# A change to a kernel

A Trainium2 kernel in raw Bass. Each change is traced through the code before it is run; then its result is given, and at the end why.

## The inputs

From the reference program:

~~~python
kernel_name = 'mk_xattn_ffn_d2_seqx_r4_875f87'
~~~

The reference program's inputs, by name, type and shape:

~~~text
x: float32 [8, 256, 256]
ctx_1024: float32 [8, 256, 256]
mask_BxSxS2_bf0: bool [8, 256, 256]
L0_xattn_Wq: float32 [256, 256]
L0_xattn_Wk: float32 [256, 256]
L0_xattn_Wv: float32 [256, 256]
L0_xattn_Wout: float32 [256, 256]
L0_xattn_b_out: float32 [256]
L0_ffn_Wg: float32 [256, 16]
L0_ffn_bg: float32 [16]
L0_ffn_bias: float32 [16]
L0_ffn_W1: float32 [16, 256, 512]
L0_ffn_b1: float32 [16, 512]
L0_ffn_W2: float32 [16, 512, 256]
L0_ffn_b2: float32 [16, 256]
L1_xattn_Wq: float32 [256, 256]
L1_xattn_bq: float32 [256]
L1_xattn_Wk: float32 [256, 256]
L1_xattn_bk: float32 [256]
L1_xattn_Wv: float32 [256, 256]
L1_xattn_bv: float32 [256]
L1_xattn_Wo: float32 [256, 256]
L1_xattn_bo: float32 [256]
L1_ffn_ln_g: float32 [256]
L1_ffn_ln_b: float32 [256]
L1_ffn_Wr: float32 [256, 7]
L1_ffn_W1: float32 [7, 256, 1024]
L1_ffn_W3: float32 [7, 256, 1024]
L1_ffn_W2: float32 [7, 1024, 256]
L1_ffn_W1s: float32 [256, 1024]
L1_ffn_W3s: float32 [256, 1024]
L1_ffn_W2s: float32 [1024, 256]
~~~

## The kernel

This version passes the check below. Parts that the changes do not touch are left out, as marked.

~~~python
from contextlib import ExitStack, contextmanager
import numpy as np
import concourse.bass as bass
from concourse import mybir
F32 = mybir.dt.float32
F32R = mybir.dt.float32r
BF16 = mybir.dt.bfloat16
I32 = mybir.dt.int32
U32 = mybir.dt.uint32
U8 = mybir.dt.uint8
ALU = mybir.AluOpType
ACT = mybir.ActivationFunctionType
AX = mybir.AxisListType
P = 128
B, S, D = 8, 256, 256
T = B * S
NT = T // P
TPB = S // P
DC = D // P
H = 16
DK = D // H
# ... lines 22 to 24 left out
STACK_Q = (0, 0, 0, 1, 1, 2)
STACK_K = (0, 1, 2, 0, 1, 0)
KS = len(STACK_Q) * DK
G = 4
KT = KS + 2 * G
NG = H // G
ROWS = P // G
# ... lines 32 to 58 left out
def alloc(nc, ctx):
    def sb(name, shape, dt=F32):
        return ctx.enter_context(nc.sbuf_tensor(name, shape, dt))
# ... lines 62 to 68 left out
    m["before"] = sb("before", [P, P], BF16)
    m["minus"] = sb("minus", [P, G, S], BF16)
# ... lines 71 to 90 left out
def load_stack(eng, stack, j, parts_dram, w, n, loaded, only=range(PARTS)):
# ... lines 92 to 98 left out
def free(u):
    return u + 1
def ready(u, n=0):
    return u + 1 + n
def attend_block(nc, m, a, layer, W, parts_dram, vals, fill, ctxT, x=None, masks=None, ye=None, constants=False, ahead=None, router=None):
    causal = masks is not None
    KINDS = (1, 0)
    biased = "bq" in W
    ctx = ExitStack()
    with ctx:
        def sb(name, shape, dt=F32):
            return ctx.enter_context(nc.sbuf_tensor(f"{name}_{layer}", shape, dt))
        signal = ctx.enter_context(signals(nc, m["resting"]))
        def sem(name):
            return signal(f"{name}_{layer}")
        pool_stepped, pool_splits = sem("pool_stepped"), [0]
        measured = sem("measured")
        def sems(name, n=2):
            return [sem(f"{name}{j}") for j in range(n)]
        RING = 2
        if ahead is None:
            wk, wv, wq, wo = (sb(n, [P, DC, D]) for n in ("wk", "wv", "wq", "wo"))
            bo = sb("bo", [P, D])
            cst = sb("cst", [P, 2, DC, S])
        else:
            wk, wv, wq, wo, bo, bias, bvb, cst = (ahead[n] for n in ("wk", "wv", "wq", "wo", "bo", "bias", "bvb", "cst"))
        qs, ks = sb("qs", [KT, 2, H, S], BF16), sb("ks", [KT, 2, H, S], BF16)
        stacks = (qs, ks)
        top_parts = sb("top_parts", [P, 2, TPB, 2, G], BF16)
        probs = sb("probs", [P, 2, G, TPB * S])
        v = sb("v", [P, 2, TPB, H, ROWS])
        o = sb("o", [P, 2, S])
        share = sb("share", [P, 2, TPB, G])
        on = sb("on", [P, 2, TPB, H, DK])
        oT = sb("oT", [P, DC, S])
        stats = sb("stats", [P, TPB, 6])
        mv = sb("mv", [P, TPB, 2])
        row_stats = sb("row_stats", [P, NT + 2 * TPB, 6])
        mean_var = sb("mean_var", [P, NT + 2 * TPB, 2])
        spread = sb("spread", [P, NT])
        bits = sb("bits", [P, NT])
        near = sb("near", [P, NT])
        rstd = sb("rstd", [P, NT])
        offset = sb("offset", [P, NT])
        warm = sb("warm", [P, 1])
        h = sb("h", [P, 2, TPB, D])
        hT = sb("hT", [P, 2, DC, S])
        full = sb("full", [P, 2, len(KINDS), DC, S])
        rest = sb("rest", [P, len(KINDS), DC, S])
        parts = sb("cut", [P, 2, len(KINDS), PARTS, DC, S], BF16)
        if ye is not None:
# ... lines 150 to 156 left out
        ps = ctx.enter_context(nc.psum_tensor(f"att_ps_{layer}", [P, 8, 512], F32))
        SB, TB, OB, MB, XB = 0, 2, 4, 6, 7
# ... lines 159 to 175 left out
        top_ready, top_turned, row_ready = sem("top_ready"), sem("top_turned"), sem("row_ready")
        scoredT, exped, valued, o_ready = sem("scoredT"), sem("exped"), sem("valued"), sem("o_ready")
# ... lines 178 to 181 left out
        AHEAD = 2 * H
# ... lines 183 to 188 left out
        UNITS = [(0, 0, 4), (1, 0, 2), (1, 2, 2)] if causal else [(t, x, 2) for t in range(TPB) for x in (0, 2)]
        NU = len(UNITS)
# ... lines 191 to 195 left out
        def after(at):
            n, j, r, g = at
            return (n, j, r, g + 1) if g + 1 < NG else (n + 1, 1 - j, r + j, 0)
        def prior(at):
            n, j, r, g = at
            return (n, j, r, g - 1) if g else (n - 1, 1 - j, None, NG - 1)
        def group(at):
            return at[0] * NG + at[3]
        def unit_bank(at, u):
            return SB + (at[3] * NU + u) % RING
        def fed(n):
            return not isinstance(n, int) or n + FEED < B
        def normed_ahead(n):
            return not isinstance(n, int) or n + NORM < B
        def batches(eng, batch):
            batch(0, 0, 0, True, False)
            with eng.Fori(0, (B - NORM - 1) // 2) as i:
                batch(2 * i + 1, 1, i, False, False)
                batch(2 * i + 2, 0, i + 1, False, False)
            for n in range(B - NORM, B):
                batch(n, n % 2, n // 2, False, n == B - 1)
        def by_query(at):
            return ps[:, OB + at[3] % 2, S:2 * S].rearrange("p (t x r) -> p t x r", t=TPB, x=G)
        def early(f):
# ... lines 220 to 225 stand in the diff
            if kind in ("all", "out"):
                return not (isinstance(n, int) and n == 0)
            return fed(n)
        def xres_tile(n, t):
            return m["xres"][:, bass.ds(n * TPB + t, 1), :].rearrange("p a d -> p (a d)")
        def split(eng, f, w):
            j, at = f % 2, KINDS.index(w)
            whole, r, pt = full[:, j, at], rest[:, at], parts[:, j, at]
            eng.wait_ge(taken[w], f + 1)
            if f >= 2:
                eng.wait_ge(parts_stored[j], 16 * len(KINDS) * (f // 2))
            first = eng.tensor_copy(pt[:, 0], whole)
            eng.drain()
            eng.tensor_tensor(r, whole, pt[:, 0], ALU.subtract)
            eng.drain()
            second = eng.tensor_copy(pt[:, 1], r)
            eng.drain()
            third = eng.tensor_tensor(pt[:, 2], r, pt[:, 1], ALU.subtract)
            if f == 0 and w == 0:
                first.then_inc(piece_ready, 1)
                second.then_inc(piece_ready, 1)
            third.then_inc(parts_ready[w], 1)
# ... lines 248 to 274 left out
        def root(eng, f, n):
            def of(ap, lo=f * TPB):
                return ap[:, lo:lo + n * TPB]
# ... lines 278 to 301 left out
        def _(sp):
# ... lines 303 to 336 left out
            def first_queries():
# ... lines 338 to 341 left out
                for part in range(PARTS):
                    sp.wait_ge(pieces_stored[part], 16)
                    load_stack(sp, qs, 0, parts_dram, 0, 0, stacks_loaded[0], (part,))
# ... lines 345 to 358 left out
            for f in range(FEED, B):
# ... lines 360 to 362 left out
                sp.wait_ge(scoredT, (f + 1) * H)
# ... lines 364 to 372 left out
        def _(pool):
# ... lines 374 to 385 left out
            def values(n):
                pool.wait_ge(v_taken, n + 1)
                if n >= 2:
                    pool.wait_ge(valued, (n - 1) * NG + 2)
                for t in range(TPB):
                    to = v[:, n % 2, t, :, 0:DK]
                    if biased:
                        last = pool.tensor_tensor(to, vals[:, n * TPB + t], bvb[:].rearrange("p (h d) -> p h d", h=H), ALU.add)
# ... lines 394 to 396 left out
            def join_bias(f):
                pool.wait_ge(h_ready, f + 1)
                xt = m["xres"][:, f * TPB:(f + 1) * TPB]
                pool.tensor_tensor(xt, xt, bo[:].unsqueeze(1).to_broadcast([P, TPB, D]), ALU.add).then_inc(bo_joined, 1)
# ... lines 401 to 403 left out
            if constants:
# ... lines 405 to 409 left out
                for part in range(2):
                    pool.drain()
                    last = pool.affine_select(out=m["minus"][:], in_=m["minus"][:], compare_op=ALU.not_equal, fill=-1.0,
                                              base=-(KS + part * G), pattern=[[-1, G], [0, S]], channel_multiplier=1)
# ... lines 414 to 452 left out
            for n in range(B):
# ... lines 454 to 461 left out
                if fed(n):
                    if ye is not None:
                        split_stepwise(pool, f, 1)
                    else:
                        split(pool, f, 1)
# ... lines 467 to 470 left out
                if fed(n):
                    split(pool, f, 0)
# ... lines 473 to 481 left out
        def _(dve):
# ... lines 483 to 495 left out
            def reduce(at, u):
                qt, x0, heads = UNITS[u]
                dve.wait_ge(scored, ready(group(at) * NU + u))
                src = ps[:, unit_bank(at, u), :].rearrange("p (h k) -> p h k", h=heads)[:, :, 0:keys(qt)]
                dve.tensor_reduce(tops_at(at[3])[:, qt, x0:x0 + heads], src, AX.X, ALU.max).then_inc(reduced, 1)
            def tops(at):
                g = at[3]
                tp, pt = tops_at(g), top_parts[:, g % 2]
                floor = FLOOR if causal else -3e38
                dve.drain()
                dve.tensor_scalar(pt[:, :, 0], tp, floor, None, ALU.max)
                dve.drain()
                dve.scalar_tensor_tensor(out=pt[:, :, 1], in0=tp, scalar=floor, in1=pt[:, :, 0], op0=ALU.max, op1=ALU.subtract).then_inc(top_ready, 1)
            def normalize(at):
                n, j, r, g = at
                dve.wait_ge(o_turned, ready(group(at)))
# ... lines 512 to 519 left out
                dve.tensor_tensor(on[:, j, :, g * G:(g + 1) * G, :], by_query(at)[:, :, :, 0:DK],
                                  dst.unsqueeze(3).to_broadcast([P, TPB, G, DK]), ALU.mult).then_inc(normed, 1)
            def residual(n):
                dve.wait_ge(bo_joined, n + 1)
                dve.wait_ge(out_made, n + 1)
                xt = m["xres"][:, bass.ds(n * TPB, TPB), :]
                dve.tensor_tensor(xt, xt, ps[:, XB, :].rearrange("p (t d) -> p t d", t=TPB), ALU.add).then_inc(out_taken, 1)
            def statistics(n, t):
                dve.bn_stats(stats[:, t, :], xres_tile(n, t))
            def aggregate(n):
                dve.drain()
                for t in range(TPB):
                    dve.bn_aggr(mv[:, t, :], stats[:, t, :])
                dve.drain()
                moved = dve.tensor_copy(m["mv"][:, bass.ds(n * TPB, TPB), :], mv[:])
                if isinstance(n, int) and n == B - 2:
                    moved.then_inc(measured, 1)
            def set_keys(j):
                for g in range(NG):
                    last = dve.tensor_copy(ks[KS:KT, j, g * G:(g + 1) * G, :], m["minus"][KS:KT])
                last.then_inc(keys_set, 1)
            def batch(n, j, r, first, last):
                f = n + NORM
# ... lines 543 to 555 stand in the diff
                                dve.drain()
                            combine(f, t, c)
                        if g == 1 and gathered and u < TPB:
                            if u == 0:
                                dve.drain()
                            moments(f, u, (1 - j,))
                        if g in (0, 1) and first and ye is None:
                            if g == 0 and u == 0:
                                dve.wait_ge(x_loaded[2], 16)
                            for i in range(2 * (g * NU + u), min(2 * (g * NU + u + 1), (B - NORM) * TPB)):
                                moments(NORM + i // TPB, i % TPB)
                        if g == 3 and u == 0 and not first:
                            residual(n - 1)
                            dve.drain()
# ... lines 570 to 576 stand in the diff
                        set_keys(1)
                    if g == 1 and gathered:
                        dve.drain()
                        averages(f, (1 - j,)).then_inc(spread_ready, 1)
                    if g == 1 and first and ye is None:
                        dve.drain()
                        for i in range(NORM, B):
                            closing = averages(i)
                        closing.then_inc(spread_ready, 1)
                    if g == 3 and not first:
                        aggregate(n - 1)
            def prepare(f, n, k):
                for i in range(f, f + n):
                    if ye is not None:
                        rows_back(dve, i)
                        for c in range(2):
                            if c:
                                dve.drain()
                            for t in range(TPB):
# ... lines 596 to 612 left out
            if ye is not None:
                dve.memset(v[:], 1.0).then_inc(v_cleared, 1)
                set_keys(0)
                set_keys(1)
                split(dve, 0, 1)
                prepare(0, 1, 1)
                split(dve, 1, 1)
                split(dve, 0, 0)
                prepare(1, 1, 2)
                prepare(NORM - 1, 1, 3)
            else:
                prepare(0, 1, 1)
                split(dve, 0, 1)
                prepare(1, NORM - 1, 2)
                split(dve, 0, 0)
                if constants:
                    dve.wait_ge(minus_ready, 1)
                set_keys(0)
                if causal:
# ... lines 632 to 642 stand in the diff
            dve.drain()
            for t in range(TPB):
                statistics(B - 1, t)
            aggregate(B - 1)
        @block.scalar
        def _(act):
            lead(act, exped, RING)
            def norm_rows(f, j, t):
                if t == 0:
                    if ye is not None:
                        act.wait_ge(root_ready, f + 1)
                    elif isinstance(f, int):
                        act.wait_ge(root_ready, (1, 2, 2, 3)[min(f, NORM)])
                    else:
                        act.wait_ge(root_ready, 3)
                    if not (isinstance(f, int) and f < 2):
                        act.wait_ge(h_turned, f - 1)
                i = bass.ds(f * TPB + t, 1)
                last = act.activation(h[:, j, t, :], xres_tile(f, t), ACT.Identity, scale=rstd[:, i], bias=offset[:, i])
                if t == TPB - 1:
                    last.then_inc(h_ready, 1)
            def take_turned(f, j):
# ... lines 665 to 667 left out
                act.activation(hT[:, j].rearrange("p c s -> p (c s)"), ps[:, place(f, OB), :], ACT.Copy).then_inc(hT_ready, 1)
            def take_whole(f, j, w):
                bank, to = place(f, (TB, SB)[w]), full[:, j, KINDS.index(w)]
# ... lines 671 to 676 left out
                else:
                    last = act.activation(to.rearrange("p c s -> p (c s)"), ps[:, bank, :], ACT.Copy)
                last.then_inc(taken[w], 1)
            def take_values(f):
                act.wait_ge(v_made, f + 1)
                act.activation(vals[:, bass.ds(f * TPB, TPB), :, :],
                               ps[:, place(f, OB), :].rearrange("p (t h d) -> p t h d", t=TPB, h=H), ACT.Copy).then_inc(v_taken, 1)
            def take(at):
                g = at[3]
                act.wait_ge(valued, ready(group(at), 2))
                act.wait_ge(normed, free(group(at)))
                act.activation(o[:, g % 2], ps[:, OB + g % 2, 0:S], ACT.Copy).then_inc(o_ready, 1)
            def take_all(n):
                act.wait_ge(all_turned, n + 1)
                act.activation(oT[:].rearrange("p c s -> p (c s)"), ps[:, XB, :], ACT.Copy).then_inc(all_taken, 1)
            def take_unit(n, j, slot):
                kind, f = TAKEN.get(slot), n + FEED
                if kind is None or not comes(n, kind):
                    return
                if kind == "k":
                    take_whole(f, j, 1)
                elif kind == "rows":
                    take_turned(f, j)
                elif kind == "q":
                    take_whole(f, j, 0)
                elif kind == "v":
                    take_values(f)
                elif kind == "all":
                    take_all(n - 1)
# ... lines 706 to 716 stand in the diff
                        take_unit(n, j, slot)
                        act.wait_ge(scoredT, ready(n * H + slot, AHEAD))
# ... lines 719 to 724 stand in the diff
                act.activation(rstd[:, some], spread[:, some], ACT.Sqrt).then_inc(root_made, 1)
            if ye is not None:
                act.wait_ge(ahead["loaded"], ahead["count"])
                act.activation(warm[:], m["ident"][:, 0:1], ACT.Sqrt)
                for f in range(FEED):
                    take_whole(f, f, 1)
                    take_values(f)
            square_root(0, 1, 1)
            for f in range(FEED):
                if ye is None and f:
                    take_whole(f, f, 1)
                for t in range(TPB):
                    norm_rows(f, f, t)
                if ye is None and f == 0:
                    take_whole(f, f, 1)
                take_turned(f, f)
                if f and ye is not None:
                    square_root(NORM - 1, 1, 3)
                    act.activation(warm[:], offset[:, 0:1], ACT.Exp)
                take_whole(f, f, 0)
                if f == 0:
                    square_root(1, 1 if ye is not None else NORM - 1, 2)
                if ye is None:
# ... lines 748 to 753 stand in the diff
        @block.tensor
        def _(pe):
            lead(pe, valued, 2)
            lead(pe, scoredT, AHEAD)
            def turn_rows(f, j):
                pe.wait_ge(h_ready, f + 1)
                for t in range(TPB):
                    for c in range(DC):
                        last = pe.transpose(ps[:, place(f, OB), c * S + t * P:c * S + (t + 1) * P], h[:, j, t, c * P:(c + 1) * P], m["ident"][:])
                last.then_inc(h_turned, 1)
            def make_queries(f, j, dh):
                if dh == 0:
                    pe.wait_ge(hT_ready, f + 1)
                for c in range(DC):
                    last = pe.matmul(ps[:, place(f, TB), dh * S:(dh + 1) * S], wq[:, c, dh * P:(dh + 1) * P], hT[:, j, c, :],
                                     start=c == 0, stop=c == DC - 1)
                if dh == DC - 1:
                    last.then_inc(made[0], 1)
# ... lines 772 to 783 left out
                if t == TPB - 1:
                    last.then_inc(v_made, 1)
            def score(at, u):
                n, j, r, g = at
                qt, x0, heads = UNITS[u]
                if g == 0 and u == 0:
                    pe.wait_ge(stacks_loaded[j], 16 * len(STACK_Q) * 2 * (r + 1))
                    if causal:
                        pe.wait_ge(shut_ready, n + 1)
                pe.wait_ge(reduced, free(group(at) * NU + u))
                for x1 in range(heads):
                    hd = g * G + x0 + x1
                    out = ps[:, unit_bank(at, u), x1 * 512 // heads:x1 * 512 // heads + keys(qt)]
                    last = pe.matmul(out, qs[0:KS, j, hd, qt * P:(qt + 1) * P], ks[0:KS, j, hd, 0:keys(qt)], start=True, stop=not causal)
                    if causal:
                        last = pe.matmul(out, m["identb"][:], closed(n, 0, qt, 0, keys(qt)), start=False, stop=True)
                last.then_inc(scored, 1)
            def closed(n, w, t, lo, hi):
                return shut[:, w, bass.ds(n, 1), t, lo:hi].rearrange("p a k -> p (a k)")
# ... lines 803 to 811 stand in the diff
                n, j, r, g = at
                hd = g * G + x0
                if x0 == 0:
                    pe.wait_ge(row_ready, ready(group(at)))
                if x0 == 0 and g == 0:
                    pe.wait_ge(keys_set, 1 if ye is None and isinstance(n, int) and n == 0 else 2)
                pe.wait_ge(exped, free(n * H + hd))
                col = 0
                for kt in range(TPB):
                    q0 = first_q(kt)
                    out = ps[:, TB + x0 % RING, col:col + S - q0]
                    col += S - q0
                    last = pe.matmul(out, ks[:, j, hd, kt * P:(kt + 1) * P], qs[:, j, hd, q0:S], start=True, stop=not causal)
                    if causal:
                        last = pe.matmul(out, m["identb"][:], closed(n, 1, kt, q0, S), start=False, stop=True)
                last.then_inc(scoredT, 1)
            def value(at):
                n, j, r, g = at
                if g == 0:
                    pe.wait_ge(v_ready, n + 1)
                pe.wait_ge(normed, free(group(at)))
                pe.wait_ge(exped, ready(n * H + g * G + G - 1, RING))
                for kt in range(TPB):
                    q0 = first_q(kt)
                    for x0 in range(G):
                        last = pe.matmul(ps[x0 * ROWS:(x0 + 1) * ROWS, OB + g % 2, q0:S], v[:, j, kt, g * G + x0, :],
                                         probs[:, g % 2, x0, kt * S:kt * S + S - q0], start=kt == 0, stop=kt == TPB - 1,
                                         tile_position=(0, x0 * ROWS))
                last.then_inc(valued, 1)
            def turn_o(at):
                g = at[3]
                pe.wait_ge(o_ready, ready(group(at)))
# ... lines 844 to 846 left out
            def turn_all(n, j):
                pe.wait_ge(normed, ready(n * NG + NG - 1, 2))
# ... lines 849 to 860 left out
            def feed(n, j, r, slot):
                if slot not in SLOTS or not comes(n, SLOTS[slot][0]):
                    return
                kind, half = SLOTS[slot]
                f = n + FEED
                first = isinstance(n, int) and n == 0
                if kind == "k":
                    if half == 0:
                        pe.wait_ge(v_taken, f)
                    make_keys(f, j, r + 1, half)
                elif kind == "rows":
                    pe.wait_ge(taken[1], f + 1)
                    turn_rows(f, j)
                elif kind == "all":
                    if fed(n):
                        pe.wait_ge(hT_ready, f + 1)
                    else:
                        pe.wait_ge(out_taken, n)
                        pe.wait_ge(v_taken, B)
                    turn_all(n - 1, 1 - j)
                elif kind == "q":
                    if half == 0 and not first:
                        pe.wait_ge(all_taken, n)
                    make_queries(f, j, half)
                elif kind == "out":
                    if half == 0 and fed(n):
                        pe.wait_ge(taken[0], f + 1)
                    project(n - 1, half)
                elif kind == "v":
                    if half == 0 and first:
                        pe.wait_ge(taken[0], f + 1)
                    elif half == 0:
                        pe.wait_ge(out_taken, n + 1)
                    make_values(f, j, half)
# ... lines 895 to 924 stand in the diff
            if ahead is None:
                pe.wait_ge(wk_loaded, 16)
            else:
                pe.wait_ge(ahead["loaded"], ahead["count"])
            if ye is not None:
                for f in range(FEED):
                    for c in range(DC):
                        make_keys(f, f, 0, c)
                    for t in range(TPB):
                        make_values(f, f, t)
            for f in range(FEED):
                if ye is None:
                    for c in range(DC):
                        make_keys(f, f, 0, c)
                else:
                    pe.wait_ge(v_taken, f + 1)
                turn_rows(f, f)
                if f and ye is not None:
                    pe.wait_ge(taken[1], FEED)
                    for u in range(RING):
                        score((0, 0, 0, 0), u)
                if f == 0 and ahead is None:
                    pe.wait_ge(wq_loaded, 16)
                for c in range(DC):
                    make_queries(f, f, c)
                if ye is None:
                    if f == 0:
                        pe.wait_ge(wv_loaded, 16)
                    for t in range(TPB):
                        make_values(f, f, t)
            if ye is None:
                for w in KINDS:
                    pe.wait_ge(taken[w], FEED)
            pe.wait_ge(v_taken, FEED)
            if constants:
# ... lines 960 to 965 stand in the diff
            turn_o(ended)
            pe.wait_ge(out_taken, B)
            turn_all(B - 1, 1)
            for t in range(TPB):
                project(B - 1, t)
def route_block(nc, m, layer, E, a, hall, router, shared=None, biases=None, rows=None, W=None, ctxT=None, ahead=None):
    ctx = ExitStack()
    with ctx:
        def sb(name, shape, dt=F32):
            return ctx.enter_context(nc.sbuf_tensor(f"{name}_r{layer}", shape, dt))
        signal = ctx.enter_context(signals(nc, m["resting"]))
        def sem(name):
            return signal(f"{name}_r{layer}")
        def sems(name, n=2):
            return [sem(f"{name}{j}") for j in range(n)]
        capped = layer == 1
        N2 = 2 * NT
        wr, w_loaded = router["wr"], router["loaded"]
        bias = lng = router["table"]
# ... lines 985 to 1014 left out
        ps = ctx.enter_context(nc.psum_tensor(f"route_ps_{layer}", [P, 8, 512], F32))
        TB, LB, RB, CB, WB = 0, 2, 4, 5, 6
        QUARTERS = 1 if capped else 4
        BQ, TQ = B // QUARTERS, NT // QUARTERS
# ... lines 1019 to 1069 left out
        def _(act):
            act.wait_ge(var_ready, 1)
            act.activation(m["rstd"][:, LAST_ROWS], m["rstd"][:, LAST_ROWS], ACT.Sqrt).then_inc(root_ready, 1)
            def take_across(n):
                act.wait_ge(across_made, n + 1)
                act.activation(across[:, n], ps[0:E, WB + n % 2, 0:S], ACT.Copy).then_inc(across_ready, 1)
            for n in range(B):
# ... lines 1077 to 1080 left out
                act.activation(hT[:, j].rearrange("p c s -> p (c s)"), ps[:, TB + j, :], ACT.Copy).then_inc(hT_ready[j], 1)
# ... lines 1082 to 1087 left out
        def _(pe):
            pe.wait_ge(w_loaded, loads)
            def turn(n):
# ... lines 1091 to 1094 left out
                for t in range(TPB):
                    for c in range(DC):
                        last = pe.transpose(ps[:, TB + j, c * S + t * P:c * S + (t + 1) * P], hall[:, n * TPB + t, c * P:(c + 1) * P], m["ident"][:])
                last.then_inc(turned[j], 1)
            ranks = ps[:, RB, 0:N2 * E].rearrange("p (c t e) -> p c t e", c=2, t=NT)
            def rank(q):
                pe.wait_ge(picked, q + 1)
                lo, hi = q * TQ, (q + 1) * TQ
                pe.matmul(ranks[:, :, lo:hi], m["before"][:], pick[:, :, lo:hi], start=q == 0, stop=False, skip_group_check=True)
                for t in range(lo, min(hi, NT - 1)):
                    n = NT - 1 - t
                    pe.matmul(ranks[:, :, t + 1:NT], m["ones"][:], pick[:, :, t].unsqueeze(2).to_broadcast([P, 2, n, E]),
# ... lines 1107 to 1145 left out
            pe.matmul(ranks[:, 1], m["ones"][:], firsts[:].unsqueeze(1).to_broadcast([P, NT, E]),
                      start=False, stop=True, skip_group_check=True).then_inc(ranks_made, 1)
        @block.vector
        def _(dve):
# ... lines 1150 to 1154 left out
            def norm(n):
# ... lines 1156 to 1163 left out
                if capped:
                    dve.drain()
                    dve.tensor_tensor(hn[:, n], hn[:, n], lng[:, 0].unsqueeze(1).to_broadcast([P, TPB, D]), ALU.mult)
                    dve.drain()
                    last = dve.tensor_tensor(hall[:, n * TPB:(n + 1) * TPB], hn[:, n], lng[:, 1].unsqueeze(1).to_broadcast([P, TPB, D]), ALU.add)
# ... lines 1169 to 1171 left out
            def pick_two(q):
                tiles = slice(q * TQ, (q + 1) * TQ)
                def over_tiles(ap):
                    return ap.unsqueeze(1).to_broadcast([P, TQ, E])
                def over_experts(ap):
                    return ap.unsqueeze(2).to_broadcast([P, TQ, E])
# ... lines 1178 to 1211 left out
            def over_all(ap):
                return ap.unsqueeze(1).to_broadcast([P, N2, E])
# ... lines 1214 to 1220 left out
            else:
                dve.wait_ge(totals_made, 1)
                then(dve.tensor_reduce(load[:], ps[:, CB, 0:TQ * E].rearrange("p (t e) -> p e t", t=TQ), AX.X, ALU.add))
                then(dve.tensor_tensor(full[:], load[:].unsqueeze(2).to_broadcast([P, E, NT]), steps[:].unsqueeze(1).to_broadcast([P, E, NT]), ALU.is_gt))
                then(dve.tensor_reduce(nblk[:], full[:], AX.X, ALU.add))
                then(dve.tensor_tensor(cum[:], nblk[:].unsqueeze(1).to_broadcast([P, E, E]), upto[:], ALU.mult))
# ... lines 1227 to 1247 left out
            else:
# ... lines 1249 to 1253 left out
                then(dve.tensor_tensor(past[:], last_blk[:].unsqueeze(1).to_broadcast([P, NB0, E]), blocks[:].unsqueeze(2).to_broadcast([P, NB0, E]), ALU.is_le))
# ... lines 1255 to 1257 left out
def experts0_block(nc, m, a, rows, ye, b1, b2, b_loaded):
    ctx = ExitStack()
    with ctx:
        def sb(name, shape, dt=F32):
            return ctx.enter_context(nc.sbuf_tensor(f"{name}_e0", shape, dt))
# ... lines 1263 to 1281 left out
        ps = ctx.enter_context(nc.psum_tensor("e0_ps", [P, 8, 512], F32))
        XB, HB, YB, OB = 0, 2, 4, 6
# ... lines 1284 to 1301 left out
        def _(sp):
            def load(i, j):
                n = RING * i + j
                e = sp.value_load(m["block_expert"][0:1, bass.ds(n, 1)], min_val=0, max_val=E0 - 1)
                sp.wait_ge(y_made, free(n))
# ... lines 1307 to 1313 left out
        def _(pool):
            pool.wait_ge(owners_ready, 1)
            for n in range(NB0):
                pool.wait_ge(turned, free(n))
                pool.indirect_dma_start(x[:, n % RING], None, rows, bass.IndirectOffsetOnAxis(ap=owner[:, n:n + 1], axis=0)).then_inc(x_loaded[n % RING], 16)
        @block.scalar
        def _(act):
# ... lines 1321 to 1326 left out
            def hide(i, j):
                n = RING * i + j
                e = act.value_load(m["block_expert"][0:1, bass.ds(n, 1)], min_val=0, max_val=E0 - 1)
                act.wait_ge(hid_made, ready(n, MADE))
                act.wait_ge(y_made, free(n) + Y_MADE - 2)
# ... lines 1332 to 1335 left out
            def store(i, j):
                n = RING * i + j
                act.wait_ge(y_ready, ready(n, 2))
# ... lines 1339 to 1352 left out
        def _(dve):
# ... lines 1354 to 1366 left out
            for k in range(0, 2 * NT, MARKS):
                some, t = slice(k, k + MARKS), k % NT
                dve.tensor_tensor(in_block[:, some], m["count"][:, 0:NB0].unsqueeze(1).to_broadcast([P, MARKS, NB0]),
                                  blk[:, some].unsqueeze(2).to_broadcast([P, MARKS, NB0]), ALU.is_equal).then_inc(blocks_marked, 1)
                dve.tensor_tensor(in_lane[:, some], m["count"][:].unsqueeze(1).to_broadcast([P, MARKS, P]),
                                  lane[:, some].unsqueeze(2).to_broadcast([P, MARKS, P]), ALU.is_equal)
                dve.drain()
                dve.tensor_tensor(tokens[:, some, 1], in_block[:, some],
                                  m["tile_of"][:, t:t + MARKS].unsqueeze(2).to_broadcast([P, MARKS, NB0]), ALU.mult).then_inc(tiles_ready, 1)
# ... lines 1376 to 1381 left out
            def take_rows(i, j):
                n = RING * i + j
                dve.wait_ge(turned, ready(n, TURNED))
                dve.wait_ge(hid_made, free(n))
                dve.tensor_copy(xT[:, j % 2].rearrange("p c s -> p (c s)"), ps[:, XB + j % 2, 0:DC * P]).then_inc(xT_ready, 1)
            def take_sums(i, j):
                n = RING * i + j
                e = dve.value_load(m["block_expert"][0:1, bass.ds(n, 1)], min_val=0, max_val=E0 - 1)
                dve.wait_ge(y_made, ready(n, Y_MADE))
# ... lines 1391 to 1404 left out
        def _(pe):
# ... lines 1406 to 1408 left out
            def turn(i, j):
                n = RING * i + j
                pe.wait_ge(x_loaded[j], 16 * (i + 1))
                pe.wait_ge(xT_ready, free(n))
# ... lines 1413 to 1415 left out
            def first(i, j):
                n = RING * i + j
                pe.wait_ge(w_loaded[j], 16 * (i + 1))
                pe.wait_ge(xT_ready, ready(n, 2))
                pe.wait_ge(hid_ready, free(n))
# ... lines 1421 to 1424 left out
            def second(i, j):
                n = RING * i + j
                pe.wait_ge(hid_ready, ready(n, 2))
                pe.wait_ge(y_ready, free(n))
# ... lines 1429 to 1431 left out
            def round_of(i, known):
                for j in range(min(known, RING)):
                    if j + 1 < known:
                        first(*at(i, j + 1))
# ... lines 1436 to 1447 left out
            first(0, 0)
# ... lines 1449 to 1451 left out
def experts1_block(nc, m, a, hall, xe, ye, out, sw, sw_loaded):
    ctx = ExitStack()
    with ctx:
        def sb(name, shape, dt=F32):
            return ctx.enter_context(nc.sbuf_tensor(f"{name}_e1", shape, dt))
# ... lines 1457 to 1474 left out
        ps = ctx.enter_context(nc.psum_tensor("e1_ps", [P, 8, 512], F32))
        AB, BB, YB, XB = 0, 2, 4, 7
# ... lines 1477 to 1528 left out
        def _(sp):
            def load(v, c, row):
                sp.wait_ge(w_cut, free(routed(v, c)))
# ... lines 1532 to 1586 left out
        def _(act):
            primed(act, y_taken[0])
            def shared_high(c):
                act.activation(swp[:, c, 0], sw[:, c], ACT.Copy).then_inc(sw_high, 1)
            def weights_high(v, c):
                act.wait_ge(w_loaded[c % 2], 16 * ((v - FIRST) * (FC1 // 2) + c // 2 + 1))
                act.wait_ge(second_done, (v * FC1 + c) * 2 + 2)
                act.activation(wp[:, c % 2, 0], w[:, c % 2], ACT.Copy).then_inc(w_high, 1)
            act.wait_ge(sw_loaded, 16)
            shared_high(0)
            def rows_high(lot, half):
                act.wait_ge(x_staged, ready(lot.round0 + staged_by(lot, half), 1))
                act.activation(xT[:, 0, :, halves(lot, half)], staged[:, :, halves(lot, half)], ACT.Copy).then_inc(x_high, 1)
            def take_y(lot, bank):
                act.wait_ge(second_done, ready(lot.v * UN + UN - 2 + bank, 4))
                last = act.activation(y[:, 2 * bank:2 * bank + 2].rearrange("p n d -> p (n d)"), ps[:, YB + bank], ACT.Copy)
# ... lines 1603 to 1606 left out
            def body(lot, row, following, previous):
                v = lot.v
                for u in range(UN):
                    k, n = v * UN + u, lot.rows[u % 2]
                    act.wait_ge(first_done, ready(k, 1))
                    act.wait_ge(mixed, free(k))
                    act.activation(act_a[:, u % 2, 0:n], ps[:, AB + u % 2, 0:n], ACT.Silu).then_inc(silu_ready, 1)
                    act.wait_ge(mixed, ready(k, 2))
                    act.wait_ge(second_done, k + 3)
                    act.activation(hidp[:, u % 2, 0, 0:n], hid[:, u % 2, 0:n], ACT.Copy).then_inc(hid_high, 1)
# ... lines 1617 to 1636 left out
        def _(dve):
# ... lines 1638 to 1641 left out
            def shared_rest(c):
                dve.wait_ge(sw_high, ready(c))
                dve.tensor_tensor(swp[:, c, 1], sw[:, c], swp[:, c, 0].bitcast(F32), ALU.subtract).then_inc(sw_cut, 1)
            def weights_rest(v, c):
                dve.wait_ge(w_high, ready(routed(v, c)))
                dve.tensor_tensor(wp[:, c % 2, 1], w[:, c % 2], wp[:, c % 2, 0].bitcast(F32), ALU.subtract).then_inc(w_cut, 1)
            def stage(lot, r):
                dve.wait_ge(x_turned, ready(lot.round0 + r, 1))
                at = lot.first_row[r] if lot.tiles else r * 2 * P
                dve.tensor_copy(staged[:, :, at:at + 2 * P], ps[:, XB, :].rearrange("p (c t) -> p c t", c=DC)).then_inc(x_staged, 1)
            def rows_rest(lot, half):
                dve.drain()
                dve.wait_ge(x_high, ready(lot.v * 2 + half))
                rows = halves(lot, half)
                dve.tensor_tensor(xT[:, 1, :, rows], staged[:, :, rows], xT[:, 0, :, rows].bitcast(F32), ALU.subtract).then_inc(x_cut, 1)
            def shared_joins(lot, lo, hi):
                xt = m["xres"][:, lot.tiles[lo]:lot.tiles[lo] + hi - lo].rearrange("p n d -> p (n d)")
                return dve.tensor_tensor(xt, xt, ps[:, YB + lo // 2:YB + hi // 2].rearrange("p b f -> p (b f)"), ALU.add)
# ... lines 1660 to 1666 left out
            def finish(lot):
                v = lot.v
                if lot.tiles:
                    dve.drain()
                    dve.wait_ge(second_done, ready(v * UN + UN - 2, 4))
                    shared_joins(lot, 0, 2)
                    dve.wait_ge(second_done, ready(v * UN + UN - 1, 4))
                    shared_joins(lot, 2, lot.count).then_inc(y_taken[1], 1)
                else:
                    dve.wait_ge(second_done, ready(v * UN + UN - 1, 4))
# ... lines 1677 to 1685 left out
            def body(lot, row, following, previous):
                v = lot.v
                for u in range(UN):
                    k, n = v * UN + u, lot.rows[u % 2]
                    dve.drain()
                    dve.wait_ge(silu_ready, ready(k))
                    dve.tensor_tensor(hid[:, u % 2, 0:n], act_a[:, u % 2, 0:n], ps[:, BB + u % 2, 0:n], ALU.mult).then_inc(mixed, 1)
                    dve.wait_ge(hid_high, ready(k))
# ... lines 1694 to 1725 left out
        def _(pe):
# ... lines 1727 to 1729 left out
            def turn(lot, r):
# ... lines 1731 to 1736 left out
                pe.wait_ge(x_staged, free(lot.round0 + r))
# ... lines 1738 to 1741 left out
            def first(lot, u):
                v, c, half = lot.v, u // 2, u % 2
                t0, n = lot.first_row[half], lot.rows[half]
                if half == 0 and lot is S0:
                    pe.wait_ge(sw_cut, ready(c))
                elif half == 0 and not lot.tiles:
                    pe.wait_ge(w_cut, ready(routed(v, c), 2))
                if c == 0:
                    pe.wait_ge(x_cut, ready(v * 2 + half))
                pe.wait_ge(mixed, free(v * UN + u))
# ... lines 1752 to 1757 left out
            def second(lot, u):
                v, c, half = lot.v, u // 2, u % 2
                pe.wait_ge(hid_cut, ready(v * UN + u))
# ... lines 1761 to 1774 left out
            def body(lot, row, following, previous):
                for u in range(UN):
                    first(lot, u)
# ... lines 1778 to 1786 left out
def two_layers(nc, a, out):
    with ExitStack() as ctx:
# ... lines 1789 to 1802 left out
        with nc.sbuf_tensor("vals_0", [P, NT, H, DK], F32) as vals:
            attend_block(nc, m, a, 0, W[0], parts[0], vals, (xe1,), a["ctxT"], x=a["x"], masks=a["masks"], constants=True, router=routers[0])
        with ExitStack() as layer, signals(nc, m["resting"]) as signal:
            def sb(scope, name, shape, dt=F32):
                return scope.enter_context(nc.sbuf_tensor(f"{name}_ahead", shape, dt))
# ... lines 1808 to 1817 left out
            with nc.sbuf_tensor("vals_1", [P, NT, H, DK], F32) as vals:
# ... lines 1819 to 1859 left out
~~~

## The check

Each version is built for the chip and then run in the instruction-level simulator with its race detector on. The run must end, and the outputs must be finite and agree with the reference within bounds. A version can fail by a data race, a semaphore race, a deadlock, NaN or inf, wrong values, a read of memory that it has not written, or a refusal by the build. The simulator fills memory that was never written with NaN and refuses most reads of bytes that still belong to an earlier tile.

## Change 1, to the kernel above

~~~diff
--- before.py
+++ after.py
@@ -220,6 +220,8 @@
             return isinstance(f, int) and f < FEED
         def place(f, bank):
             return bank + f if early(f) else XB
+        def turned_tops(lo, hi):
+            return ps[KS:KT, MB, S + lo:S + hi]
         def tops_at(g):
             return ps[:, MB, (g % 2) * TPB * G:(g % 2 + 1) * TPB * G].rearrange("p (t x) -> p t x", t=TPB)
         def comes(n, kind):
@@ -543,13 +545,13 @@
                 gathered = ye is not None and normed_ahead(n)
                 for g in range(NG):
                     at = (n, j, r, g)
-                    more, started = not (last and g == NG - 1), not (first and g == 0)
+                    more, started = not (last and g >= NG - 2), not (first and g == 0)
                     for u in range(NU):
                         if g == 0 and u == 0 and gathered:
                             rows_back(dve, f)
                             dve.wait_ge(root_ready, f - 1)
                         if more:
-                            reduce(after(at), u)
+                            reduce(after(after(at)), u)
                         if g == 0 and gathered:
                             t, c = u % TPB, u // TPB
                             if u == TPB:
@@ -570,7 +572,7 @@
                         if g == 3 and u and not first and u <= TPB:
                             statistics(n - 1, u - 1)
                     if more:
-                        tops(after(at))
+                        tops(after(after(at)))
                     if started:
                         normalize(prior(at))
                     if g == 2 and first and ye is None:
@@ -632,11 +634,12 @@
                     dve.wait_ge(later_ready, 1)
                     close(dve, 0)
                 split(dve, 1, 1)
-            for u in range(NU):
-                reduce((0, 0, 0, 0), u)
-            tops((0, 0, 0, 0))
-            if ye is None:
-                split(dve, 1, 0)
+            for g in range(2):
+                for u in range(NU):
+                    reduce((0, 0, 0, g), u)
+                tops((0, 0, 0, g))
+                if ye is None and g == 0:
+                    split(dve, 1, 0)
             batches(dve, batch)
             normalize((B - 1, 1, None, NG - 1))
             residual(B - 1)
@@ -706,11 +709,6 @@
             def batch(n, j, r, first, last):
                 for g in range(NG):
                     at = (n, j, r, g)
-                    act.wait_ge(top_turned, ready(group(at)))
-                    act.activation(qs[KS:KT, j, g * G:(g + 1) * G, :], ps[KS:KT, TB, 0:S].unsqueeze(1).to_broadcast([2 * G, G, S]),
-                                   ACT.Copy).then_inc(row_ready, 1)
-                    if not (first and g == 0):
-                        take(prior(at))
                     act.wait_ge(valued, free(group(at)))
                     for x0 in range(G):
                         slot = g * G + x0
@@ -719,6 +717,16 @@
                         act.activation(probs[:, g % 2, x0, 0:WIDE], ps[:, TB + x0 % RING, 0:WIDE], ACT.Exp, scale=DK ** -0.5).then_inc(exped, 1)
                         if slot in H_SLOTS and fed(n):
                             norm_rows(n + FEED, j, H_SLOTS.index(slot))
+                        if x0 == 1:
+                            if not (first and g == 0):
+                                take(prior(at))
+                            if not (last and g == NG - 1):
+                                set_rows(after(at))
+            def set_rows(at):
+                n, j, r, g = at
+                act.wait_ge(top_turned, ready(group(at)))
+                act.activation(qs[KS:KT, j, g * G:(g + 1) * G, :], turned_tops(0, S).unsqueeze(1).to_broadcast([2 * G, G, S]),
+                               ACT.Copy).then_inc(row_ready, 1)
             def square_root(f, n, k):
                 some = slice(f * TPB, (f + n) * TPB)
                 act.wait_ge(var_ready, k)
@@ -748,6 +756,7 @@
                     take_values(f)
             if ye is None:
                 act.activation(warm[:], offset[:, 0:1], ACT.Exp)
+            set_rows((0, 0, 0, 0))
             batches(act, batch)
             take((B - 1, 1, None, NG - 1))
             take_all(B - 1)
@@ -803,9 +812,8 @@
             def turn_tops(at):
                 n, j, r, g = at
                 pe.wait_ge(top_ready, ready(group(at)))
-                pe.wait_ge(exped, free(n * H + g * G))
                 for t in range(TPB):
-                    last = pe.matmul(ps[KS:KT, TB, t * P:(t + 1) * P], top_parts[:, g % 2, t].rearrange("p a g -> p (a g)"),
+                    last = pe.matmul(turned_tops(t * P, (t + 1) * P), top_parts[:, g % 2, t].rearrange("p a g -> p (a g)"),
                                      m["identb"][:], start=True, stop=True, tile_position=(0, KS))
                 last.then_inc(top_turned, 1)
             def scoreT(at, x0):
@@ -895,30 +903,31 @@
             def batch(n, j, r, first, last):
                 for g in range(NG):
                     at = (n, j, r, g)
-                    more, started = not (last and g == NG - 1), not (first and g == 0)
+                    more, started = not (last and g >= NG - 2), not (first and g == 0)
                     def score_next(u):
                         if more and u < NU:
-                            score(after(at), u)
+                            score(after(after(at)), u)
                     if first and g == NG - 1 and ahead is None:
                         pe.wait_ge(wo_loaded, 16)
                     score_next(0)
-                    turn_tops(at)
-                    if started:
-                        value(prior(at))
-                    score_next(1)
                     scoreT(at, 0)
                     feed(n, j, r, g * G)
                     if ye is not None and first and g == 0:
                         pe.wait_ge(taken[0], FEED)
                     scoreT(at, 1)
+                    if started:
+                        value(prior(at))
+                    score_next(1)
+                    feed(n, j, r, g * G + 1)
+                    if not (last and g == NG - 1):
+                        turn_tops(after(at))
+                    scoreT(at, 2)
                     score_next(2)
-                    feed(n, j, r, g * G + 1)
+                    feed(n, j, r, g * G + 2)
+                    scoreT(at, 3)
+                    score_next(3)
                     if started:
                         turn_o(prior(at))
-                    scoreT(at, 2)
-                    score_next(3)
-                    feed(n, j, r, g * G + 2)
-                    scoreT(at, 3)
                     feed(n, j, r, g * G + 3)
             if constants:
                 pe.wait_ge(ident_ready, 1)
@@ -960,6 +969,10 @@
                 pe.wait_ge(identb_ready, 1)
             for u in range(0 if ye is None else RING, NU):
                 score((0, 0, 0, 0), u)
+            score((0, 0, 0, 1), 0)
+            turn_tops((0, 0, 0, 0))
+            for u in range(1, NU):
+                score((0, 0, 0, 1), u)
             batches(pe, batch)
             ended = (B - 1, 1, None, NG - 1)
             value(ended)
~~~

### Trace

1. The hunks, in order.
- `turned_tops(lo, hi)`: new view `ps[KS:KT, MB, S+lo:S+hi]`, partitions 96:104, bank MB=6, columns 256:512. `tops_at` uses the same bank, columns 0:16, all partitions.
- Vector `batch`: `more` ends at g>=2 of the last batch; `reduce` and `tops` run for `after(after(at))`. Touches `scored`, `reduced`, `top_ready`, banks SB 0/1, bank 6, `top_parts[:, g%2]`.
- Vector prologue: reduces and tops for groups 0 and 1.
- Scalar `batch`: the row copy becomes `set_rows`, reading `turned_tops`; it and `take(prior)` move behind exp x0=1. Prologue gains `set_rows((0,0,0,0))`. Touches `top_turned`, `row_ready`, `qs[KS:KT]`.
- `turn_tops`: writes bank 6 instead of TB; drops `pe.wait_ge(exped, free(n*H+g*G))`.
- Tensor `batch`: scores two groups ahead, `turn_tops(after(at))`, order changed. Prologue scores group 1 and turns tops of group 0.

2. Counts. Groups are k = n*4+g, 0..31. Scores, reduces and tops: prologue 0 and 1, then k+2 for k=0..29, so 32 groups on each engine. `turn_tops` and `set_rows`: prologue 0, then k+1 for k=0..30, again 32. Wait values `ready(k)` = k+1 match the increment order.

3. The `reduced` wait. `score` waits `reduced >= free(i)` = i+1 for unit i, while `reduce(i)` itself waits `scored >= i+1`. Without an offset the passing code would block at i=0, so `reduced` carries a lead. With RING=2 banks the lead is taken as 2, like `lead(act, exped, RING)`; the line is left out. So score of unit i waits for the real reduce of unit i-2. Bank parity: `at[3]*NU+u` with NU=3 gives 0..11 per batch, alternating across batches as before.

4. Prologue of layer 0 (causal, NU=3, `ye` None). Tensor: units 0,1,2 (group 0), unit 3, `turn_tops(0)`, units 4,5. Vector: reduce 0,1,2, tops(0), `split(dve,1,0)`, reduce 3,4,5, tops(1). Does it block? Unit 3 needs reduce 1; `turn_tops(0)` needs `top_ready >= 1`, given by tops(0) after reduce 2, which needs only unit 2. Unit 4 needs reduce 2, unit 5 needs reduce 3, which follows `split(dve,1,0)` waiting on `taken[0] >= 2`, already awaited by `pe.wait_ge(taken[w], FEED)`. Every wait here is met.

5. Bank 6, TensorE write against VectorE write. `turn_tops(0)` writes partitions 96:104 of bank 6, quadrant 3. `reduce` writes `tops_at(g)`, bank 6, partitions 0:128, so quadrant 3 too. The Trainium skill, "PSUM — Partial Sum Buffer", states that two engines on one bank and quadrant at once collide, also at disjoint columns, and that guards go by bank and quadrant. Are these ordered?
- `turn_tops(0)` waits `top_ready >= 1` only: it follows tops(0).
- Vector's next bank-6 access is `reduce((0,0,0,1),0)`, unit 3, waiting `scored >= 4`. That increment comes from `score((0,0,0,1),0)`, issued before `turn_tops(0)`.
- No printed Vector line waits on `top_turned` or `row_ready`. The waits inside `split(dve,1,0)` are on `taken` and `parts_stored`, which precede `turn_tops(0)`.
So reduce of unit 3 and the two matmuls of `turn_tops(0)` have no order in either direction: both follow tops(0), neither waits for the other. Reduce of unit 4 waits `scored >= 5`, from a matmul issued after `turn_tops(0)`; matmuls complete in program order by the Trainium skill, "TensorE: Matmul & The Clock Gate", so that one is ordered. The unit-3 pair remains.

6. Bank 6, ScalarE read against VectorE. `set_rows(0)` waits `top_turned >= 1` and reads partitions 96:104 of bank 6. Reduces of units 4 and 5 and tops(1) wait on `scored >= 5`, `scored >= 6`. Those scores wait only on `reduced`, never on `row_ready`; the first `row_ready` wait is in `scoreT((0,0,0,0),0)`, after unit 6 is scored. So the ScalarE read is unordered against Vector's writes (units 3 to 6) and reads in tops(1), same bank and quadrant 3. A second unguarded pair.

7. A middle trip, k=5 (n=1, g=1), NU=3. Tensor order: score unit 21, scoreT 0 and 1, value(4), score unit 22, `turn_tops(6)`, scoreT 2, score unit 23. `turn_tops(6)` waits `top_ready >= 7`, given in Vector's trip 4. Vector's trip 5 reduces unit 22 after `scored >= 23`, issued before `turn_tops(6)`; score 22 waits only for reduce 20. Reduce 21 and 22 are therefore unordered with `turn_tops(6)`, and `set_rows(6)` is unordered with reduce 23 and tops(7). The conflict repeats each group up to k=29.

8. The removed `exped` wait. It guarded bank TB, which `turn_tops` no longer writes; `scoreT` keeps its own `exped` wait. The new hazard is `turn_tops(k+1)` overwriting `turned_tops` before `set_rows(k)` reads it. `scoreT(k,0)` waits `row_ready >= k+1` and comes earlier in trip k, which closes it for the first trip too.

9. `top_parts[:, g%2]`. tops(k+2) overwrites the slot that `turn_tops(k)` reads. tops(k+2) follows reduce of its unit 0, scored at the start of trip k, after `turn_tops(k)` in trip k-1 or the prologue. Matmul completion order plus `scored` closes it.

10. `qs[KS:KT]` at a batch boundary. `set_rows((n+1,1-j,..,0))` runs in trip (n,3) and writes slot 1-j, heads 0:4, last read by scoreT of batch n-1, which precede `turn_tops` in program order; `top_turned` orders them. The stack loads into slot 1-j are in lines left out.

11. Earlier stack wait. `score` of (n+1, group 0) now waits `stacks_loaded[1-j]` at trip (n,2). The load for batch n+1 waits on `scoredT` for batch n-1 complete, reached before batch n starts. The split and store lines feeding it are partly left out; the printed lines show no cycle.

12. `valued`, `o_ready`, `normed`. Scalar trip k starts with `valued >= k+1`, lead 2, so value(k-2), issued in trip k-1. value(k-1) needs the last exp of k-1, from Scalar's previous trip. `take(k-1)` after exp x0=1 needs value(k-1), issued right after scoreT(k,1). scoreT(k,2) needs exp(k,0); `turn_tops(k+1)` precedes it, so `set_rows(k+1)` is released before scoreT(k,3) and `turn_o`. Scalar slot 2's wait is then met. No cycle forms here.

13. Operands. The matmul output starts at partition 96 with `tile_position=(0, KS)`, 128 fp32 columns within bank 6; `start=True` clears written-bits only, and nothing accumulates in bank 6 in the printed lines. `set_rows` reads columns 256:512, both written by the two matmuls first. Legal.

14. Weighing. The bytes are disjoint, columns 0:16 against 256:512, so the data flow is sound; the fault is sharing bank 6, quadrant 3, among three engines without guards. The first pair, `turn_tops(0)` against reduce of unit 3, is unordered on every schedule and arises in the layer 0 prologue, ahead of any deadlock that unseen lines might hold. The forecast is a PSUM bank conflict reported as a data race.

Verdict before the run: it fails with a data race (chance of passing: 10 in 100).

### Result

The version failed with a data race.

~~~text
PsumBankConflict: PSUM bank conflict (core 0): DVE WRITE(att_ps_0) and the earlier PE WRITE(att_ps_0) both use PSUM bank 6, partitions 96-127, and nothing orders them: the earlier instruction is PE instruction #58 and engine DVE is only synchronized with PE instructions through #56.
Prior Instruction I-1935 :  PE Matmult out=[dt.float32@att_ps_0_set+396672:[[4096, 8], [1, 128]]] in=[dt.bfloat16@identb_set:[[128, 128], [1, 128]], dt.bfloat16@top_parts_0_set+8:[[32, 128], [1, 8]]] start_tensor_calc=True stop_tensor_calc=True tile_size=(128, 32) tile_position=(0, 96)  update:S[top_turned_0]++1
Current Instruction I-618 : DVE TensorReduce wait:S[scored_0]>=4 out=[dt.float32@att_ps_0_set+3080:[[4096, 128], [1, 4]]] in=[dt.float32@att_ps_0_set+512:[[4096, 128], [128, 4], [1, 128]]] op=AluOpType.max axis=AxisListType.X  update:S[reduced_0]++1
~~~

## Trying a fix

Step 5 found it: PE #58 is `turn_tops((0, 0, 0, 0))`; the DVE `TensorReduce` waiting `scored_0` >= 4 proves PE only through #56. Bank 6 needs one owner; only Vector uses `tops_at` in print, so moving that to SBUF also cures steps 6 and 7.

~~~diff
--- before.py
+++ after.py
@@ -126,4 +126,5 @@
         stacks = (qs, ks)
         top_parts = sb("top_parts", [P, 2, TPB, 2, G], BF16)
+        top_max = sb("top_max", [P, 2, TPB, G])
         probs = sb("probs", [P, 2, G, TPB * S])
         v = sb("v", [P, 2, TPB, H, ROWS])
@@ -224,5 +225,5 @@
             return ps[KS:KT, MB, S + lo:S + hi]
         def tops_at(g):
-            return ps[:, MB, (g % 2) * TPB * G:(g % 2 + 1) * TPB * G].rearrange("p (t x) -> p t x", t=TPB)
+            return top_max[:, g % 2]
         def comes(n, kind):
             if kind in ("all", "out"):
~~~

Vector leaves bank 6. Its remaining printed accesses are ordered by `top_turned` one way and by `row_ready` in `scoreT` the other; the drains in `tops` order the new tile on Vector. It takes 64 bytes per partition, which likely fit. The main risk is a hidden deadlock: `score` now waits for `shut_ready` and the stacks a group earlier, and their producers are partly left out. Chance of passing: 77 in 100.

The patched version passed the check.

The run confirms that, with Vector out of bank 6, the check finds no conflict and no deadlock; the patched version was not run on a chip. The patch cures the fault: no wait is added and the change's reordering stays whole. It gives up 64 bytes per partition for `top_max`. The try's "Bank 6 needs one owner" is too strict: in the patched version TensorE still writes bank 6 and ScalarE still reads it, and `top_turned` and `row_ready` order the two. The forecast's "which likely fit" and its deadlock risk rested on left-out lines, and the run bears out the first and did not meet the second.

## Why change 1 failed

The rule comes from the Trainium skill, "PSUM — Partial Sum Buffer": two engines on one bank and quadrant need an order, even at disjoint columns. In the passing kernel `turn_tops` wrote bank TB, guarded by its `exped` wait, which left `tops_at` in bank MB to VectorE.

That page records error status 1004 and dropped or wrong data for such overlaps, so the results on a chip could be wrong when the two coincide (not run).

The trace in hindsight. Step 5 decided it. One detail in it is loose: in `split(dve, 1, 0)` f is 1, so the `parts_stored` wait under `if f >= 2` does not run and only `taken` is waited on; nothing turns on it. Step 3 rested on a left-out line for the lead of 2 on `reduced`; steps 10 and 11 rested partly on left-out load and store lines. The patched version keeps the same waits and passes, so the simulator found no deadlock and no race there; the pass does not by itself show the value of that lead. The pairs of steps 6 and 7 were not reported, as the run stopped earlier; they follow from the code and are gone in the patched version.

To carry over. When a change moves a read or a write into a PSUM bank that another engine already uses, list every engine's reads and writes of that bank and 32-partition quadrant. For each pair from two different engines, find the semaphore wait or the barrier that orders it, directly or together with program order, also where the columns are disjoint.
